# Stage 2: who prepares the attention weight split and rotary tables for each layer, and how the Pool engine's layer loop is arranged

A Trainium2 kernel in raw Bass, reviewed for correctness before it was run.

## The reference

~~~python
import numpy as np
import jax
import jax.numpy as jnp
def _softmax(x, axis=-1):
    return jax.nn.softmax(x, axis=axis)
def _gelu(x):
    return jax.nn.gelu(x, approximate=True)
def _silu(x):
    return jax.nn.silu(x)
def _sigmoid(x):
    return jax.nn.sigmoid(x)
def _layernorm(x, axis=-1, eps=1e-05):
    m = jnp.mean(x, axis=axis, keepdims=True)
    v = jnp.var(x, axis=axis, keepdims=True)
    return (x - m) / jnp.sqrt(v + eps)
def _scatter_add(tgt, idx, src, axis=0):
    return tgt.at[idx].add(src)
def _segment_sum(src, seg, n):
    return jax.ops.segment_sum(src, seg, n)
kernel_name = 'mk_seq_preln_d1_jaxref_r8_a20de1'
def setup_inputs(seed: int=0):
    np.random.seed(seed)
    _w = jnp.asarray
    def _L0_attn_setup():
        import jax, jax.numpy as jnp
        import numpy as np
        B, S, E, H = (4, 256, 128, 16)
        HD = E // H
        key = jax.random.key(seed)
        ks = jax.random.split(key, 9)
        s_in = 1.0 / np.sqrt(E)
        return {'x': jax.random.normal(ks[0], (B, S, E), dtype=jnp.float32), 'Wq': jax.random.normal(ks[1], (E, E), dtype=jnp.float32) * s_in, 'bq': jax.random.normal(ks[2], (E,), dtype=jnp.float32) * 0.01, 'Wk': jax.random.normal(ks[3], (E, E), dtype=jnp.float32) * s_in, 'bk': jax.random.normal(ks[4], (E,), dtype=jnp.float32) * 0.01, 'Wv': jax.random.normal(ks[5], (E, E), dtype=jnp.float32) * s_in, 'bv': jax.random.normal(ks[6], (E,), dtype=jnp.float32) * 0.01, 'Wo': jax.random.normal(ks[7], (E, E), dtype=jnp.float32) * s_in, 'bo': jax.random.normal(ks[8], (E,), dtype=jnp.float32) * 0.01}
    _L0_attn_in = _L0_attn_setup()
    def _L0_ffn_setup():
        import jax, jax.numpy as jnp
        import numpy as np
        DIM = 128
        DEPTH = 6
        HEADS = 16
        DIM_HEAD = 64
        WINDOW = 32
        INNER = HEADS * DIM_HEAD
        DIM_INNER = int(DIM * 4 * 2 / 3)
        QK_SCALE = 8.0
        def shift_tokens(t):
            a, s = jnp.split(t, 2, -1)
            s = jnp.pad(s, ((0, 0), (1, 0), (0, 0)))[:, :-1]
            return jnp.concatenate([a, s], -1)
        def l2norm(t):
            return t / jnp.maximum(jnp.linalg.norm(t, axis=-1, keepdims=True), 1e-12)
        def rotate_half(x):
            x1, x2 = jnp.split(x, 2, -1)
            return jnp.concatenate([-x2, x1], -1)
        def rotary_tables(n):
            half = jnp.arange(0, DIM_HEAD, 2, dtype=jnp.float32)
            inv_freq = 1.0 / 10000.0 ** (half / DIM_HEAD)
            t = jnp.arange(n, dtype=jnp.float32)
            freqs = t[:, None] * inv_freq[None, :]
            freqs = jnp.concatenate([freqs, freqs], -1)
            base_scale = (half + 0.4 * DIM_HEAD) / (1.4 * DIM_HEAD)
            power = (t - n // 2) / (WINDOW // 2)
            scale = base_scale[None, :] ** power[:, None]
            scale = jnp.concatenate([scale, scale], -1)
            return (freqs, scale)
        def local_attention(q, k, v):
            b, h, n, d = q.shape
            w = WINDOW
            nw = n // w
            bq = q.reshape(b, h, nw, w, d)
            bk = k.reshape(b, h, nw, w, d)
            bv = v.reshape(b, h, nw, w, d)
            def look(t):
                p = jnp.pad(t, ((0, 0), (0, 0), (1, 0), (0, 0), (0, 0)))
                return jnp.concatenate([p[:, :, :nw], p[:, :, 1:]], axis=3)
            bk2, bv2 = (look(bk), look(bv))
            seq = jnp.arange(n).reshape(nw, w)
            seq_p = jnp.pad(seq, ((1, 0), (0, 0)), constant_values=-1)
            jt = jnp.concatenate([seq_p[:nw], seq_p[1:]], axis=1)
            it = seq[:, :, None]
            jb = jt[:, None, :]
            mask = (it < jb) | (it > jb + w) | (jb == -1)
            sim = jnp.einsum('bhwie,bhwje->bhwij', bq, bk2) * QK_SCALE
            sim = jnp.where(mask, -jnp.finfo(sim.dtype).max, sim)
            attn = jax.nn.softmax(sim, -1)
            out = jnp.einsum('bhwij,bhwje->bhwie', attn, bv2)
            return out.reshape(b, h, n, d)
        def attn_layer(x, Wqkv, qs, ksc, Wo):
            b, n, _ = x.shape
            qkv = x @ Wqkv
            q, k, v = jnp.split(qkv, 3, -1)
            sh = lambda t: t.reshape(b, n, HEADS, DIM_HEAD).transpose(0, 2, 1, 3)
            q, k, v = (sh(q), sh(k), sh(v))
            q = l2norm(q) * qs
            k = l2norm(k) * ksc
            freqs, scale = rotary_tables(n)
            cos, sin = (jnp.cos(freqs), jnp.sin(freqs))
            q = q * cos * scale + rotate_half(q) * sin * scale
            inv = 1.0 / scale
            k = k * cos * inv + rotate_half(k) * sin * inv
            out = local_attention(q, k, v)
            out = out.transpose(0, 2, 1, 3).reshape(b, n, INNER)
            return out @ Wo
        def ffn_layer(x, g, bln, W1, b1, W2, b2):
            mu = x.mean(-1, keepdims=True)
            var = ((x - mu) ** 2).mean(-1, keepdims=True)
            xn = (x - mu) / jnp.sqrt(var + 1e-05) * g + bln
            hg = xn @ W1 + b1
            a, gate = jnp.split(hg, 2, -1)
            return a * jax.nn.gelu(gate, approximate=False) @ W2 + b2
        key = jax.random.key(seed)
        ks = jax.random.split(key, 8)
        B, N = (2, 256)
        init = lambda k, shape: jax.random.normal(k, shape, jnp.float32) * 0.02
        return {'x': jax.random.normal(ks[0], (B, N, DIM), jnp.float32), 'Wqkv': init(ks[1], (DEPTH, DIM, 3 * INNER)), 'q_scale': jnp.ones((DEPTH, DIM_HEAD), jnp.float32), 'k_scale': jnp.ones((DEPTH, DIM_HEAD), jnp.float32), 'Wo': init(ks[2], (DEPTH, INNER, DIM)), 'ln_g': jnp.ones((DEPTH, DIM), jnp.float32), 'ln_b': jnp.zeros((DEPTH, DIM), jnp.float32), 'W1': init(ks[3], (DEPTH, DIM, 2 * DIM_INNER)), 'b1': jnp.zeros((DEPTH, 2 * DIM_INNER), jnp.float32), 'W2': init(ks[4], (DEPTH, DIM_INNER, DIM)), 'b2': jnp.zeros((DEPTH, DIM), jnp.float32)}
    _L0_ffn_in = _L0_ffn_setup()
    _d = {'L0_attn_x': _L0_attn_in['x'], 'L0_attn_Wq': _L0_attn_in['Wq'], 'L0_attn_bq': _L0_attn_in['bq'], 'L0_attn_Wk': _L0_attn_in['Wk'], 'L0_attn_bk': _L0_attn_in['bk'], 'L0_attn_Wv': _L0_attn_in['Wv'], 'L0_attn_bv': _L0_attn_in['bv'], 'L0_attn_Wo': _L0_attn_in['Wo'], 'L0_attn_bo': _L0_attn_in['bo'], 'L0_ffn_Wqkv': _L0_ffn_in['Wqkv'], 'L0_ffn_q_scale': _L0_ffn_in['q_scale'], 'L0_ffn_k_scale': _L0_ffn_in['k_scale'], 'L0_ffn_Wo': _L0_ffn_in['Wo'], 'L0_ffn_ln_g': _L0_ffn_in['ln_g'], 'L0_ffn_ln_b': _L0_ffn_in['ln_b'], 'L0_ffn_W1': _L0_ffn_in['W1'], 'L0_ffn_b1': _L0_ffn_in['b1'], 'L0_ffn_W2': _L0_ffn_in['W2'], 'L0_ffn_b2': _L0_ffn_in['b2']}
    _x0 = _d['L0_attn_x']
    _d['L0_attn_x'] = jax.random.normal(jax.random.fold_in(jax.random.key(seed), 1), (8, 512, 128), dtype=_x0.dtype)
    del _x0
    return _d
def reference(L0_attn_x, L0_attn_Wq, L0_attn_bq, L0_attn_Wk, L0_attn_bk, L0_attn_Wv, L0_attn_bv, L0_attn_Wo, L0_attn_bo, L0_ffn_Wqkv, L0_ffn_q_scale, L0_ffn_k_scale, L0_ffn_Wo, L0_ffn_ln_g, L0_ffn_ln_b, L0_ffn_W1, L0_ffn_b1, L0_ffn_W2, L0_ffn_b2):
    def _L0_attn_ref(x, Wq, bq, Wk, bk, Wv, bv, Wo, bo):
        import jax, jax.numpy as jnp
        import numpy as np
        B, S, E, H = (4, 256, 128, 16)
        HD = E // H
        b, s, e = x.shape
        q = x @ Wq + bq
        k = x @ Wk + bk
        v = x @ Wv + bv
        def split(t):
            return t.reshape(b, s, H, HD).transpose(0, 2, 1, 3)
        q, k, v = (split(q), split(k), split(v))
        scale = 1.0 / np.sqrt(HD)
        attn = jnp.einsum('bhqd,bhkd->bhqk', q, k) * scale
        causal = jnp.tril(jnp.ones((s, s), dtype=bool))
        attn = jnp.where(causal[None, None], attn, -jnp.inf)
        attn = jax.nn.softmax(attn, axis=-1)
        y = jnp.einsum('bhqk,bhkd->bhqd', attn, v)
        y = y.transpose(0, 2, 1, 3).reshape(b, s, e)
        return y @ Wo + bo
    def _L0_ffn_ref(x, Wqkv, q_scale, k_scale, Wo, ln_g, ln_b, W1, b1, W2, b2):
        import jax, jax.numpy as jnp
        import numpy as np
        DIM = 128
        DEPTH = 6
        HEADS = 16
        DIM_HEAD = 64
        WINDOW = 32
        INNER = HEADS * DIM_HEAD
        DIM_INNER = int(DIM * 4 * 2 / 3)
        QK_SCALE = 8.0
        def shift_tokens(t):
            a, s = jnp.split(t, 2, -1)
            s = jnp.pad(s, ((0, 0), (1, 0), (0, 0)))[:, :-1]
            return jnp.concatenate([a, s], -1)
        def l2norm(t):
            return t / jnp.maximum(jnp.linalg.norm(t, axis=-1, keepdims=True), 1e-12)
        def rotate_half(x):
            x1, x2 = jnp.split(x, 2, -1)
            return jnp.concatenate([-x2, x1], -1)
        def rotary_tables(n):
            half = jnp.arange(0, DIM_HEAD, 2, dtype=jnp.float32)
            inv_freq = 1.0 / 10000.0 ** (half / DIM_HEAD)
            t = jnp.arange(n, dtype=jnp.float32)
            freqs = t[:, None] * inv_freq[None, :]
            freqs = jnp.concatenate([freqs, freqs], -1)
            base_scale = (half + 0.4 * DIM_HEAD) / (1.4 * DIM_HEAD)
            power = (t - n // 2) / (WINDOW // 2)
            scale = base_scale[None, :] ** power[:, None]
            scale = jnp.concatenate([scale, scale], -1)
            return (freqs, scale)
        def local_attention(q, k, v):
            b, h, n, d = q.shape
            w = WINDOW
            nw = n // w
            bq = q.reshape(b, h, nw, w, d)
            bk = k.reshape(b, h, nw, w, d)
            bv = v.reshape(b, h, nw, w, d)
            def look(t):
                p = jnp.pad(t, ((0, 0), (0, 0), (1, 0), (0, 0), (0, 0)))
                return jnp.concatenate([p[:, :, :nw], p[:, :, 1:]], axis=3)
            bk2, bv2 = (look(bk), look(bv))
            seq = jnp.arange(n).reshape(nw, w)
            seq_p = jnp.pad(seq, ((1, 0), (0, 0)), constant_values=-1)
            jt = jnp.concatenate([seq_p[:nw], seq_p[1:]], axis=1)
            it = seq[:, :, None]
            jb = jt[:, None, :]
            mask = (it < jb) | (it > jb + w) | (jb == -1)
            sim = jnp.einsum('bhwie,bhwje->bhwij', bq, bk2) * QK_SCALE
            sim = jnp.where(mask, -jnp.finfo(sim.dtype).max, sim)
            attn = jax.nn.softmax(sim, -1)
            out = jnp.einsum('bhwij,bhwje->bhwie', attn, bv2)
            return out.reshape(b, h, n, d)
        def attn_layer(x, Wqkv, qs, ksc, Wo):
            b, n, _ = x.shape
            qkv = x @ Wqkv
            q, k, v = jnp.split(qkv, 3, -1)
            sh = lambda t: t.reshape(b, n, HEADS, DIM_HEAD).transpose(0, 2, 1, 3)
            q, k, v = (sh(q), sh(k), sh(v))
            q = l2norm(q) * qs
            k = l2norm(k) * ksc
            freqs, scale = rotary_tables(n)
            cos, sin = (jnp.cos(freqs), jnp.sin(freqs))
            q = q * cos * scale + rotate_half(q) * sin * scale
            inv = 1.0 / scale
            k = k * cos * inv + rotate_half(k) * sin * inv
            out = local_attention(q, k, v)
            out = out.transpose(0, 2, 1, 3).reshape(b, n, INNER)
            return out @ Wo
        def ffn_layer(x, g, bln, W1, b1, W2, b2):
            mu = x.mean(-1, keepdims=True)
            var = ((x - mu) ** 2).mean(-1, keepdims=True)
            xn = (x - mu) / jnp.sqrt(var + 1e-05) * g + bln
            hg = xn @ W1 + b1
            a, gate = jnp.split(hg, 2, -1)
            return a * jax.nn.gelu(gate, approximate=False) @ W2 + b2
        for i in range(DEPTH):
            x = attn_layer(shift_tokens(x), Wqkv[i], q_scale[i], k_scale[i], Wo[i]) + x
            x = ffn_layer(shift_tokens(x), ln_g[i], ln_b[i], W1[i], b1[i], W2[i], b2[i]) + x
        return x
    x = L0_attn_x
    x = x + _L0_attn_ref(_layernorm(x, axis=-1), L0_attn_Wq, L0_attn_bq, L0_attn_Wk, L0_attn_bk, L0_attn_Wv, L0_attn_bv, L0_attn_Wo, L0_attn_bo)
    x = x + _L0_ffn_ref(_layernorm(x, axis=-1), L0_ffn_Wqkv, L0_ffn_q_scale, L0_ffn_k_scale, L0_ffn_Wo, L0_ffn_ln_g, L0_ffn_ln_b, L0_ffn_W1, L0_ffn_b1, L0_ffn_W2, L0_ffn_b2)
    return x
_drawn_inputs = setup_inputs
def setup_inputs(seed=0):
    import zlib
    import numpy as np
    out = dict(_drawn_inputs(seed))
    spreads = {'L0_ffn_q_scale': (1.0, 0.6),
     'L0_ffn_k_scale': (1.0, 0.6),
     'L0_ffn_ln_g': (1.0, 0.6),
     'L0_ffn_ln_b': (0.0, 0.8),
     'L0_ffn_b1': (0.0, 0.8),
     'L0_ffn_b2': (0.0, 0.1)}
    factors = {'L0_attn_bq': 29.791,
     'L0_attn_bk': 64.0,
     'L0_attn_bv': 4.838,
     'L0_attn_bo': 5.476,
     'L0_ffn_W1': 3.666,
     'L0_ffn_W2': 3.6}
    for name, (base, spread) in spreads.items():
        noise = np.random.default_rng([zlib.crc32(name.encode()), seed]).standard_normal(out[name].shape)
        drawn = base * np.exp(spread * noise) if base else spread * noise
        out[name] = jnp.asarray(drawn.astype(out[name].dtype))
    for name, factor in factors.items():
        out[name] = (out[name] * factor).astype(out[name].dtype)
    return out
~~~

## The kernel before

This version passed the check below.

Parts that the change does not touch are left out, as marked.

~~~python
from contextlib import ExitStack
import numpy as np
import concourse.bass as bass
from concourse import mybir
F32 = mybir.dt.float32
BF16 = mybir.dt.bfloat16
F32R = mybir.dt.float32r
ACT = mybir.ActivationFunctionType
ALU = mybir.AluOpType
AX = mybir.AxisListType.X
P = 128
NSEQ, SEQ, DIM = 8, 512, 128
TOK = NSEQ * SEQ
HEADS = 16
EPS = 1e-5
HD1, PADH = 8, 32
GROUPS = HEADS * PADH // P
HPG = P // PADH
QB = SEQ // P
UNITS = GROUPS * QB * HPG
SETS = UNITS // HPG
UNIT_LIST = [(g, b, i) for g in range(GROUPS) for b in range(QB) for i in range(HPG)]
TR_LAG, PV_LAG = 4, 7
N_PROBS = 8
WO_AT, RES_LN_AT, X_LN_AT, PREP_AT = 9, 12, 18, 24
PREP_STEP = 3
FIRST_AT, FIRST_STEP = 0, 2
QUERIES, KEYS_OF, VALUES = range(3)
PROJECTIONS = 3 * GROUPS
DIAG_VECTOR, DIAG_POOL = (0, 1, 2), (3,)
DEPTH, HD, WIN = 6, 64, 32
INNER = HEADS * HD
PAIRS = HEADS // 2
HALF_HD = HD // 2
QHEADS = P // HALF_HD
QUADS = HEADS // QHEADS
TOKS = SEQ // 2
STEPS = 2 * QUADS
BLK = 2 * WIN
KEYS = BLK + WIN
NBLK = SEQ // BLK
NB = TOKS // BLK
QK_SCALE = 8.0
DIM_INNER = int(DIM * 4 * 2 / 3)
CHUNKS = [(c, min(P, DIM_INNER - c)) for c in range(0, DIM_INNER, P)]
NC = len(CHUNKS)
MASKED = 1e30
# ... lines 48 to 50 left out
def build_stage1(nc, d, res_sb, u_sb):
    with ExitStack() as st:
        def sb(name, shape, dt=F32):
            return st.enter_context(nc.sbuf_tensor(name, shape, dt))
        def sem(name):
            return st.enter_context(nc.semaphore(name))
        bank = [st.enter_context(nc.psum_tensor(f"s1_bank{i}", [P, 512], F32)) for i in range(8)]
# ... lines 58 to 93 left out
        S = {n: sem("s1_" + n) for n in names}
# ... lines 95 to 102 left out
        def sequences(eng, prepare, unit, finish):
# ... lines 104 to 107 left out
            units(0, 0, first=True)
            with eng.Fori(0, NSEQ // 2 - 1) as pair:
                units(pair * 2 + 1, 1)
                units(pair * 2 + 2, 0)
# ... lines 112 to 136 left out
        def _(sp):
            for dst, src in loads:
                sp.dma_start(dst, src).then_inc(S["loaded"], 16)
            sp.dma_start(res_sb[:, SEQ:], d["x"][:, SEQ:]).then_inc(S["others_loaded"], 16)
        @block.gpsimd
        def _(pool):
            pool.memset(mean_w[:, :], 1.0 / DIM).then_inc(S["const_ready"], 1)
            pool.memset(eps[:, :], EPS).then_inc(S["const_ready"], 1)
            def normalise(s, u):
                n = P * (UNIT_LIST[u][1] + 1)
                pool.wait_ge(S["rden_done"], s * UNITS + (u + 1))
                row = probs[:, u % N_PROBS, 0:n]
                nc.gpsimd.tensor_tensor(row, row, rden[:, u:u + 1].to_broadcast([P, n]), ALU.mult)\
                  .then_inc(S["probs_done"], 1)
            def diag(s, par, h):
                pool.wait_ge(S["q_split"], s * GROUPS + (h // HPG + 1))
                rows = own_rows[:, h % HPG:h % HPG + 1].to_broadcast([P, SEQ])
                nc.gpsimd.tensor_tensor(q_diag[:, par, h, :], q_split[:, :].bitcast(F32), rows, ALU.mult)\
                  .then_inc(S["diag_pool"], 1)
            def prepare(s, par, k):
# ... lines 157 to 176 left out
        def _(act):
# ... lines 178 to 201 left out
            def unit(s, par, t, first, last):
# ... lines 203 to 205 left out
                if of and not on_vector(of[2]):
                    copy_out(act.wait_ge, lambda o, i: nc.scalar.activation(o, i, ACT.Copy), of[0], of[2], first)\
                        .then_inc(S["pt_scalar"], 1)
                if t < UNITS:
# ... lines 210 to 216 left out
                if of and (of[2] + 1) % (QB * HPG) == 0:
                    g = of[2] // (QB * HPG)
                    act.wait_ge(S["pv_done"], of[0] * SETS + (of[2] + 1) // HPG)
                    if g == 0 and not first:
                        act.wait_ge(S["wo_done"], of[0])
                    nc.scalar.activation(y_t[:, g, :], y_bank[:, :], ACT.Copy).then_inc(S["y_ready"], 1)
                if t < UNITS and not first:
                    if t == RES_LN_AT + 1:
# ... lines 225 to 237 left out
        def _(dve):
# ... lines 239 to 241 left out
            def centre(k, src):
                wait(dve, S["ln_xn"], k)
                dve.wait_ge(S["ln_mean"], k + 1)
                nc.vector.tensor_tensor(xc[:, :], src, proj_bank[:, :], ALU.subtract).then_inc(S["ln_xc"], 1)
            def divide(k, dst):
                dve.wait_ge(S["ln_rstd"], k + 1)
# ... lines 248 to 257 left out
            def query_rest(s, g):
                dve.wait_ge(S["q_ready"], s * GROUPS + (g + 1))
                rows = slice(2 * PADH, 3 * PADH)
                nc.vector.tensor_tensor(q_split[rows, :], q_t[rows, :], q_split[rows, :].bitcast(F32), ALU.subtract)\
                  .then_inc(S["q_split"], 1)
            def key_rest(s, par, g):
                dve.wait_ge(S["k_ready"], s * GROUPS + (g + 1))
                rows = slice(PADH, 2 * PADH)
                nc.vector.tensor_tensor(k_t[rows, par, g, :], k_raw[rows, :], k_t[rows, par, g, :].bitcast(F32),
                                        ALU.subtract).then_inc(S["k_split"], 1)
            def values(s, par, b):
                dve.wait_ge(S["proj_done"], s * PROJECTIONS + (3 * b + 3))
# ... lines 270 to 454 left out
V_UNITS = [(half, j) for half in range(2) for j in range(NBLK)]
V_PER_STEP = len(V_UNITS) // STEPS
LAG_MIX, LAG_NORM, LAG_SCORE, LAG_VALUE = 1, 2, 3, 4
WO_STEP = LAG_VALUE
LN_STEP = WO_STEP + 1
POOL_Q = [(head, head // 2) for head in range(1, QHEADS)]
VECTOR_Q = [(0, 0)] + [(head, 1 - head // 2) for head in range(QHEADS)]
LN_SCALE = 2.0 ** 16
NORM_FLOOR = 1e-24
def build_stage2(nc, d, res_sb, u_sb, out, depth):
    with ExitStack() as st:
        def sb(name, shape, dt=F32):
            return st.enter_context(nc.sbuf_tensor(name, shape, dt))
        def sem(name):
            return st.enter_context(nc.semaphore(name))
        proj_ps = st.enter_context(nc.psum_tensor("s2_proj", [P, 2, 2, TOKS], F32))
        bank = [st.enter_context(nc.psum_tensor(f"s2_bank{i}", [P, 512], F32)) for i in range(2, 8)]
        ss_bank, score_bank, v_bank, y_bank = bank[0], bank[1:3], bank[3:5], bank[5]
        up_bank = [tuple(proj_ps[:, i, :, :].rearrange("p a t -> p (a t)") for i in range(2)),
                   (v_bank[0][:, :], v_bank[1][:, :]), (score_bank[0][:, :], score_bank[1][:, :])]
        w_high = sb("s2_w_high", [P, QUADS * 4 * P + INNER], F32R)
        w_rest = sb("s2_w_rest", [P, QUADS * 4 * P + INNER], F32R)
        wqk = [w[:, 0:QUADS * 4 * P].rearrange("p (a b n) -> p a b n", a=QUADS, b=4) for w in (w_high, w_rest)]
        wv = [w[:, QUADS * 4 * P:] for w in (w_high, w_rest)]
        wo = sb("s2_wo", [P, PAIRS, DIM])
        qk_scale = sb("s2_qk_scale", [P, 4])
# ... lines 481 to 508 left out
        y_t = sb("s2_y", [P, PAIRS, SEQ])
        w_raw = y_t[:, :, :].rearrange("p a t -> p (a t)")[:, 0:QUADS * 4 * P + INNER]
        xf = sb("s2_xf", [P, SEQ])
        xc = sb("s2_xc", [P, SEQ])
# ... lines 513 to 516 left out
        hid = [[v_flat[:, c * SEQ:(c + 1) * SEQ] for c in range((par + 1) * NC, (par + 2) * NC)] for par in range(2)]
        names = ("const_in consts cast zeroed attn_w ffn_w tables w_high w_rest xs_in xs_high xs_rest proj_done sq_done sqadd_done prod_done "
                 "add_done ss_done guard_done log_done inv_done norm_done qd_done score_done max_done exp_done "
                 "rden_done probs_done tr_done pt_done v_mm v_done pv_done y_done wo_done attn_res "
                 "xf_in f_mean f_xc f_sq f_var f_log f_rstd f_xn f_xa f_up f_gate f_hid f_down ffn_res "
                 "sum_done stored").split()
        S = {n: sem("s2_" + n) for n in names}
        N_ATTN_DMA, N_FFN_DMA = 6, 3
        NQP = len(POOL_Q)
        block = st.enter_context(nc.Block())
        def seq_of(t, s):
            return t[:, bass.ds(s * SEQ, SEQ)]
        def steps(eng, l, body):
            for p in range(STEPS):
                body(l, 0, p, True)
            with eng.Fori(1, NSEQ) as s:
                for p in range(STEPS):
                    body(l, s, p, False)
# ... lines 535 to 546 left out
        def _(sp):
# ... lines 548 to 552 left out
            def layer(l, first):
# ... lines 554 to 556 left out
                if not first:
                    sp.wait_ge(S["attn_res"], l * NSEQ)
                for dst, src in ((w_raw[:, 0:QUADS * 4 * P], of_layer("f_wqk")),
                                 (w_raw[:, QUADS * 4 * P:], of_layer("f_wv")),
                                 (wo[:, :, :].rearrange("p a n -> p (a n)"), of_layer("f_wo")),
                                 (qk_scale[:, :], of_layer("f_qk_scale")),
                                 (rot_cos[:, :, 0, :], d["c_cos"]), (rot_sin[:, :, 0, :], d["c_sin"])):
                    sp.dma_start(dst, src).then_inc(S["attn_w"], 16)
                def shifted(s):
                    at = s * SEQ if isinstance(s, int) else sp.snap(s * SEQ)
# ... lines 567 to 581 left out
                for dst, src in ((w1[:, :], of_layer("f_w1")),
                                 (w2[:, :, :].rearrange("p a n -> p (a n)"), of_layer("f_w2")),
                                 (vec[:, :], of_layer("f_vec"))):
                    sp.dma_start(dst, src).then_inc(S["ffn_w"], 16)
                with sp.Fori(1, NSEQ) as s:
                    shifted(s)
                    shifted_ffn(s - 1)
                shifted_ffn(NSEQ - 1)
            layer(0, True)
            if depth > 1:
                with sp.Fori(1, depth) as l:
                    layer(l, False)
            sp.wait_ge(S["sum_done"], 1)
# ... lines 595 to 609 left out
                                     inv_norm[src, par, 1, :], ALU.mult)
        def copy_out(eng_wait, copy, n, p, first):
            m = n - LAG_VALUE
            if not (first and p == LAG_VALUE):
                eng_wait(S["pv_done"], m)
            for h in range(2):
                eng_wait(S["tr_done"], 2 * m + (h + 1))
                copy(probs_t[0:KEYS, h, :, :, :].rearrange("p b h q -> p (b h q)"), score_bank[h][0:KEYS, :])\
                    .then_inc(S["pt_done"], 1)
        @block.gpsimd
        def _(pool):
            pool.memset(xs_raw[:, 0:WIN + 1], 0.0).then_inc(S["zeroed"], 1)
            pool.memset(xf[:, 0:1], 0.0).then_inc(S["zeroed"], 1)
            pool.memset(k_t[:, :, :, 0:WIN], 0.0).then_inc(S["zeroed"], 1)
            pool.memset(q_diag[:, :, :, :, :, :].rearrange("p a b c h q -> p (a b c h q)"), 0.0).then_inc(S["consts"], 1)
            pool.memset(mean_w[:, :], 1.0 / DIM).then_inc(S["consts"], 1)
            pool.memset(eps[:, :], EPS).then_inc(S["consts"], 1)
            pool.memset(ln_shift[:, :], 0.5 * float(np.log(LN_SCALE))).then_inc(S["consts"], 1)
            pool.wait_ge(S["consts"], 4)
            def step(l, s, p, first):
                n = step_no(l, s, p)
                def rotate(half):
                    par = place(p, LAG_MIX)[2]
                    nc.gpsimd.tensor_tensor(rotated[:, par, :, half, :], rotated[:, par, :, half, :],
                                            by_sin[:, :, 1 - half, :], (ALU.subtract, ALU.add)[half])\
                      .then_inc(S["add_done"], 1)
                def normalise(h, written):
                    m, par = n - LAG_SCORE, place(p, LAG_SCORE)[2]
                    if written is not None:
                        pool.wait_ge(S["qd_done"], written)
                    pool.wait_ge(S["rden_done"], 2 * m + (h + 1))
                    part = probs[:, par, h, :, :]
                    by = rden[:, par, h, :].unsqueeze(2).to_broadcast([P, NB, KEYS])
                    nc.gpsimd.tensor_tensor(part, part, by, ALU.mult).then_inc(S["probs_done"], 1)
                norm, score = live(s, p, LAG_NORM, first), live(s, p, LAG_SCORE, first)
                mix = live(s, p, LAG_MIX, first)
                if p == 0 and live(s, p, 0, first):
                    pool.wait_ge(S["xs_high"], l * NSEQ + s + 1)
                    nc.gpsimd.tensor_tensor(xs_rest[:, :], xs_raw[:, :], xs_high[:, :].bitcast(F32), ALU.subtract)\
                      .then_inc(S["xs_rest"], 1)
                written = NQP * (n - LAG_NORM + 1) if norm else None
                if mix:
                    m = n - LAG_MIX
                    pool.wait_ge(S["sq_done"], m + 1)
                    nc.gpsimd.tensor_tensor(sq[:, :, 0, :], sq[:, :, 0, :], sq[:, :, 1, :], ALU.add)\
                      .then_inc(S["sqadd_done"], 1)
                if norm:
                    m = n - LAG_NORM
                    pool.wait_ge(S["inv_done"], m + 1)
                    pool.wait_ge(S["add_done"], 2 * m + 2)
                    if not (first and p < LAG_NORM + 2):
                        pool.wait_ge(S["score_done"], 2 * m - 2)
                    pool.wait_ge(S["add_done"], 2 * m + 2)
                    if mix:
                        pool.wait_ge(S["sqadd_done"], m + 2)
                    else:
                        pool.wait_ge(S["probs_done"], 2 * (n - LAG_SCORE))
                    for i, (head, half) in enumerate(POOL_Q):
                        if i:
                            pool.wait_ge(S["qd_done"], NQP * m + i)
                        write_q(nc.gpsimd, p, head, half).then_inc(S["qd_done"], 1)
                if score:
                    normalise(0, written)
                    normalise(1, None)
                if mix:
                    if norm and not score:
                        pool.wait_ge(S["qd_done"], written)
                    m = n - LAG_MIX
                    pool.wait_ge(S["prod_done"], 2 * m + 2)
                    rotate(0)
                    rotate(1)
            with pool.Fori(0, depth) as l:
                pool.wait_ge(S["attn_w"], l * (16 * N_ATTN_DMA) + 16 * N_ATTN_DMA)
                for half in (1, 0):
                    for i in range(2):
                        by = qk_scale[:, 2 * i + half:2 * i + half + 1].to_broadcast([P, SEQ])
                        for t in (rot_cos, rot_sin):
                            nc.gpsimd.tensor_tensor(t[:, i, half, :], t[:, i, 0, :], by, ALU.mult)\
                              .then_inc(S["tables"], 1)
                    if half:
                        pool.wait_ge(S["tables"], l * 8 + 4)
                nc.gpsimd.tensor_copy(w_high[:, :], w_raw).then_inc(S["w_high"], 1)
                pool.wait_ge(S["w_high"], l + 1)
                nc.gpsimd.tensor_tensor(w_rest[:, :], w_raw, w_high[:, :].bitcast(F32), ALU.subtract)\
                  .then_inc(S["w_rest"], 1)
                steps(pool, l, step)
        @block.scalar
        def _(act):
            act.wait_ge(S["consts"], 4)
            def v_unit(l, s, p, i):
                q = p * V_PER_STEP + i
                half, j = V_UNITS[q]
                act.wait_ge(S["v_mm"], (l * NSEQ + s) * len(V_UNITS) + (q + 1))
                nc.scalar.activation(v[0:KEYS, half, j, :], v_bank[i][0:KEYS, :], ACT.Copy).then_inc(S["v_done"], 1)
            def centred_square(f):
                act.wait_ge(S["f_xc"], f + 1)
                nc.scalar.activation(rstd[:, :], xc[:, :], ACT.Square).then_inc(S["f_sq"], 1)
            def inverse_std(f):
                act.wait_ge(S["f_var"], f + 1)
                nc.scalar.activation(rstd[:, :], ss_bank[:, :], ACT.Ln, bias=eps[:, 0:1]).then_inc(S["f_log"], 1)
                act.wait_ge(S["f_log"], f + 1)
                nc.scalar.activation(rstd[:, :], rstd[:, :], ACT.Exp, scale=-0.5).then_inc(S["f_rstd"], 1)
            def step(l, s, p, first):
                n = step_no(l, s, p)
                full = live(s, p, 0, first)
                if p == 0:
                    act.preload_act_table_set("natural_log_exp_and_others")
                f = l * NSEQ + s - 1
                ln = full and not first
                if live(s, p, LAG_VALUE, first) and p > 0:
                    copy_out(act.wait_ge, lambda o, i: nc.scalar.activation(o, i, ACT.Copy), n, p, first)
                if full and p == 0:
                    act.wait_ge(S["xs_in"], (l * NSEQ + s) * 32 + 32)
                    if not first:
                        act.wait_ge(S["proj_done"], n)
                    nc.scalar.activation(xs_high[:, :], xs_raw[:, :], ACT.Copy).then_inc(S["xs_high"], 1)
                if full and p > 0:
                    v_unit(l, s, p, 0)
                if live(s, p, LAG_NORM, first):
                    m, par = n - LAG_NORM, place(p, LAG_NORM)[2]
                    act.wait_ge(S["guard_done"], m + 1)
                    nc.scalar.activation(inv_norm[:, par, :, :], inv_norm[:, par, :, :], ACT.Ln, scale=LN_SCALE)\
                      .then_inc(S["log_done"], 1)
                    act.wait_ge(S["log_done"], m + 1)
                    nc.scalar.activation(inv_norm[:, par, :, :], inv_norm[:, par, :, :], ACT.Exp, scale=-0.5,
                                         bias=ln_shift[:, 0:1]).then_inc(S["inv_done"], 1)
                if ln and p == LN_STEP + 1:
                    centred_square(f)
                if ln and p == LN_STEP + 2:
                    inverse_std(f)
                if live(s, p, LAG_SCORE, first):
                    m, par = n - LAG_SCORE, place(p, LAG_SCORE)[2]
                    if not (first and p < LAG_SCORE + 2):
                        act.wait_ge(S["tr_done"], 2 * m - 2)
                    for h in range(2):
                        act.wait_ge(S["max_done"], 2 * m + (h + 1))
                        for b in range(NB):
                            last = nc.scalar.activation(probs[:, par, h, b, :],
                                                        score_bank[h][:, b * KEYS:(b + 1) * KEYS], ACT.Exp,
                                                        scale=-1.0, bias=neg_max[:, par, h, b:b + 1],
                                                        accum_out=den[:, par, h, b:b + 1])
                        last.then_inc(S["exp_done"], 1)
                if full and p == 0:
                    v_unit(l, s, p, 0)
                if full:
                    v_unit(l, s, p, 1)
                if full:
                    act.wait_ge(S["proj_done"], n + 1)
                    if not (first and p == 0):
                        act.wait_ge(S["ss_done"], n)
                    nc.scalar.activation(sq[:, :, :, :], proj_ps[:, :, :, :], ACT.Square)\
                      .then_inc(S["sq_done"], 1)
                if live(s, p, LAG_VALUE, first):
                    m = n - LAG_VALUE
                    quad, half, _ = place(p, LAG_VALUE)
                    act.wait_ge(S["pv_done"], m + 1)
                    if p == LAG_VALUE and not first:
                        act.wait_ge(S["wo_done"], l * NSEQ + s)
                    nc.scalar.activation(y_t[:, 2 * quad:2 * quad + 2, half * TOKS:(half + 1) * TOKS],
                                         y_bank[:, :].rearrange("p (a t) -> p a t", a=2), ACT.Copy)\
                      .then_inc(S["y_done"], 1)
            def ffn_gate(f):
                for c, (_, m) in enumerate(CHUNKS):
                    act.wait_ge(S["f_up"], f * NC + (c + 1))
                    nc.scalar.activation(gate[c][0:m, :], up_bank[c][1][0:m, :], ACT.Gelu,
                                         bias=vec[0:m, 2 + NC + c:3 + NC + c]).then_inc(S["f_gate"], 1)
            with act.Fori(0, depth) as l:
                steps(act, l, step)
                act.wait_ge(S["ffn_w"], l * (16 * N_FFN_DMA) + 16 * N_FFN_DMA)
                f = l * NSEQ + NSEQ - 1
                ffn_gate(l * NSEQ)
                ffn_gate(l * NSEQ + 1)
                centred_square(f)
                ffn_gate(l * NSEQ + 2)
                inverse_std(f)
                ffn_gate(l * NSEQ + 3)
                with act.Fori(4, NSEQ) as s:
                    ffn_gate(l * NSEQ + s)
        @block.vector
        def _(dve):
            dve.wait_ge(S["const_in"], 48)
            nc.vector.tensor_copy(ident_b[:, :], ident[:, :]).then_inc(S["cast"], 1)
            nc.vector.tensor_copy(band_b[:, :, :].rearrange("p a k -> p (a k)"),
                                  by_sin[:, :, :, :].rearrange("p a b t -> p (a b t)")[:, 0:2 * NB * KEYS])\
              .then_inc(S["cast"], 1)
            dve.wait_ge(S["consts"], 4)
            dve.wait_ge(S["cast"], 2)
            def centre(f):
                dve.wait_ge(S["f_mean"], f + 1)
                nc.vector.tensor_tensor(xc[:, :], xf[:, :], ss_bank[:, :], ALU.subtract).then_inc(S["f_xc"], 1)
            def divide(l, s):
                f = l * NSEQ + s
                dve.wait_ge(S["f_rstd"], f + 1)
                nc.vector.tensor_tensor(xc[:, :], xc[:, :], rstd[:, :], ALU.mult).then_inc(S["f_xn"], 1)
            def scale_shift(l, s):
                f = l * NSEQ + s
                dve.wait_ge(S["ffn_w"], l * (16 * N_FFN_DMA) + 16 * N_FFN_DMA)
                dve.wait_ge(S["f_xn"], f + 1)
                nc.vector.tensor_scalar(seq_of(xa, s), xc[:, :], ln_g, ln_b, ALU.mult, ALU.add).then_inc(S["f_xa"], 1)
            def ffn_hidden(f, par):
                for c, (_, m) in enumerate(CHUNKS):
                    dve.wait_ge(S["f_gate"], f * NC + (c + 1))
                    nc.vector.scalar_tensor_tensor(hid[par][c][0:m, :], up_bank[c][0][0:m, :], vec[0:m, 2 + c:3 + c],
                                                   gate[c][0:m, :], ALU.add, ALU.mult).then_inc(S["f_hid"], 1)
            def step(l, s, p, first):
                n = step_no(l, s, p)
                ln = live(s, p, 0, first) and not first
                if ln and p == LN_STEP + 1:
                    centre(l * NSEQ + s - 1)
                norm, score = live(s, p, LAG_NORM, first), live(s, p, LAG_SCORE, first)
                def least(h):
                    m, par = n - LAG_SCORE, place(p, LAG_SCORE)[2]
                    dve.wait_ge(S["score_done"], 2 * m + (h + 1))
                    nc.vector.tensor_reduce(neg_max[:, par, h, :],
                                            score_bank[h][:, 0:NB * KEYS].rearrange("p (b k) -> p b k", k=KEYS),
                                            AX, ALU.min).then_inc(S["max_done"], 1)
                def inverse_sum(h):
                    m, par = n - LAG_SCORE, place(p, LAG_SCORE)[2]
                    dve.wait_ge(S["exp_done"], 2 * m + (h + 1))
                    nc.vector.reciprocal(rden[:, par, h, :], den[:, par, h, :]).then_inc(S["rden_done"], 1)
                if score:
                    least(0)
                if norm:
                    m = n - LAG_NORM
                    dve.wait_ge(S["inv_done"], m + 1)
                    dve.wait_ge(S["add_done"], 2 * m + 2)
                    if not (first and p < LAG_NORM + 2):
                        dve.wait_ge(S["score_done"], 2 * m - 2)
                    for c in range(2):
                        write_k(nc.vector, p, 0, c)
                if score:
                    least(1)
                if norm:
                    for c in range(2):
                        write_k(nc.vector, p, 1, c)
                if ln and p == LN_STEP + 2:
                    divide(l, s - 1)
                if score:
                    inverse_sum(0)
                if norm:
                    for head, c in VECTOR_Q[:2]:
                        write_q(nc.vector, p, head, c)
                if ln and p == LN_STEP + 2:
                    scale_shift(l, s - 1)
                if score:
                    inverse_sum(1)
                if norm:
                    for head, c in VECTOR_Q[2:]:
                        last = write_q(nc.vector, p, head, c)
                    last.then_inc(S["norm_done"], 1)
                if live(s, p, LAG_MIX, first):
                    m, par = n - LAG_MIX, place(p, LAG_MIX)[2]
                    dve.wait_ge(S["ss_done"], m + 1)
                    if not (first and p < LAG_MIX + 2):
                        dve.wait_ge(S["norm_done"], m - 1)
                        dve.wait_ge(S["qd_done"], NQP * (m - 1))
                    nc.vector.tensor_scalar(inv_norm[:, par, :, :].rearrange("p a t -> p (a t)"), ss_bank[:, :],
                                            NORM_FLOOR, None, ALU.max).then_inc(S["guard_done"], 1)
                if live(s, p, 0, first) and p == STEPS - 1:
                    copy_out(dve.wait_ge, nc.vector.tensor_copy, n + 1, 0, False)
                if live(s, p, 0, first):
                    _, half, par = place(p, 0)
                    toks = slice(half * TOKS, (half + 1) * TOKS)
                    dve.wait_ge(S["sq_done"], n + 1)
                    if not (first and p < 2):
                        dve.wait_ge(S["norm_done"], n - 1)
                        dve.wait_ge(S["qd_done"], NQP * (n - 1))
                    nc.vector.tensor_tensor(rotated[:, par, :, :, :], proj_ps[:, :, :, :], rot_cos[:, :, :, toks],
                                            ALU.mult).then_inc(S["prod_done"], 1)
                    if not (first and p == 0):
                        dve.wait_ge(S["add_done"], 2 * n)
                    nc.vector.tensor_tensor(by_sin[:, :, :, :], proj_ps[:, :, :, :], rot_sin[:, :, :, toks],
                                            ALU.mult).then_inc(S["prod_done"], 1)
                if s is NSEQ and p == WO_STEP:
                    ffn_hidden(l * NSEQ, 0)
                if not first and p == WO_STEP:
                    r = l * NSEQ + s
                    dve.wait_ge(S["wo_done"], r)
                    nc.vector.tensor_tensor(seq_of(u_sb, s - 1), y_bank[:, :], seq_of(u_sb, s - 1), ALU.add)\
                      .then_inc(S["attn_res"], 1)
            def ffn_add(f, s):
                dve.wait_ge(S["f_down"], f + 1)
                nc.vector.scalar_tensor_tensor(seq_of(u_sb, s), y_bank[:, :], b2, seq_of(u_sb, s),
                                               ALU.add, ALU.add).then_inc(S["ffn_res"], 1)
            with dve.Fori(0, depth) as l:
                dve.wait_ge(S["tables"], l * 8 + 8)
                steps(dve, l, step)
                ffn_hidden(l * NSEQ + 1, 1)
                ffn_add(l * NSEQ, 0)
                centre(l * NSEQ + NSEQ - 1)
                ffn_hidden(l * NSEQ + 2, 0)
                ffn_add(l * NSEQ + 1, 1)
                divide(l, NSEQ - 1)
                scale_shift(l, NSEQ - 1)
                ffn_hidden(l * NSEQ + 3, 1)
                ffn_add(l * NSEQ + 2, 2)
                with dve.Fori(2, NSEQ // 2) as s2:
                    for par in range(2):
                        f = l * NSEQ + s2 * 2 + par
                        ffn_hidden(f, par)
                        ffn_add(f - 1, s2 * 2 + par - 1)
                ffn_add(l * NSEQ + NSEQ - 1, NSEQ - 1)
            dve.wait_ge(S["ffn_res"], depth * NSEQ)
            nc.vector.tensor_tensor(res_sb[:, :], res_sb[:, :], u_sb[:, :], ALU.add).then_inc(S["sum_done"], 1)
        @block.tensor
        def _(pe):
            pe.wait_ge(S["const_in"], 48)
            pe.wait_ge(S["consts"], 4)
            pe.wait_ge(S["cast"], 2)
            def v_unit(l, s, p, i, first):
                q = p * V_PER_STEP + i
                half, j = V_UNITS[q]
                if not (first and p == 0):
                    pe.wait_ge(S["v_done"], (l * NSEQ + s) * len(V_UNITS) + (q - V_PER_STEP + 1))
                toks, cols = slice(j * BLK, j * BLK + KEYS), slice(half * (INNER // 2), (half + 1) * (INNER // 2))
                out_ps = v_bank[i][0:KEYS, :]
                nc.tensor.matmul(out_ps, xs_high[:, toks], wv[0][:, cols], start=True, stop=False)
                nc.tensor.matmul(out_ps, xs_high[:, toks], wv[1][:, cols], start=False, stop=False)
                nc.tensor.matmul(out_ps, xs_rest[:, toks], wv[0][:, cols], start=False, stop=True)\
                  .then_inc(S["v_mm"], 1)
            def ffn_mean(f):
                pe.wait_ge(S["xf_in"], f * 32 + 32)
                nc.tensor.matmul(ss_bank[:, :], mean_w[:, :], xf[:, :], start=True, stop=True).then_inc(S["f_mean"], 1)
            def ffn_var(f):
                pe.wait_ge(S["f_sq"], f + 1)
                nc.tensor.matmul(ss_bank[:, :], mean_w[:, :], rstd[:, :], start=True, stop=True)\
                  .then_inc(S["f_var"], 1)
            def ffn_up(f, s, c):
                at, m = CHUNKS[c]
                for i in range(2):
                    last = nc.tensor.matmul(up_bank[c][i][0:m, :], w1[:, i * DIM_INNER + at:i * DIM_INNER + at + m],
                                            seq_of(xa, s), start=True, stop=True)
                last.then_inc(S["f_up"], 1)
            def step(l, s, p, first):
                n = step_no(l, s, p)
                full = live(s, p, 0, first)
                if full and p > 0:
                    v_unit(l, s, p, 0, first)
                if live(s, p, LAG_SCORE, first):
                    m = n - LAG_SCORE
                    quad, half, par = place(p, LAG_SCORE)
                    pe.wait_ge(S["norm_done"], m + 1)
                    pe.wait_ge(S["qd_done"], NQP * (m + 1))
                    for h in range(2):
                        if not (first and p == LAG_SCORE):
                            pe.wait_ge(S["pt_done"], 2 * m + (h - 1))
                        nc.tensor.matmul(score_bank[h][:, 0:NB * KEYS], ident_b[:, :], band_b[:, half, :],
                                         start=True, stop=False, skip_group_check=True)
                        for b in range(NB):
                            at = half * TOKS + b * BLK
                            last = nc.tensor.matmul(
                                score_bank[h][:, b * KEYS:(b + 1) * KEYS],
                                q_diag[:, par, h, b, :, :].rearrange("p h q -> p (h q)"),
                                k_t[:, quad % 2, h, at:at + KEYS], start=False, stop=(b == NB - 1),
                                skip_group_check=True)
                        last.then_inc(S["score_done"], 1)
# ... lines 966 to 1061 left out
            def ffn_step(f, s, par, first=False):
# ... lines 1063 to 1066 left out
                ffn_down(f - 1, 1 - par, first)
            with pe.Fori(0, depth) as l:
                pe.wait_ge(S["attn_w"], l * (16 * N_ATTN_DMA) + 16 * N_ATTN_DMA)
                pe.wait_ge(S["w_rest"], l + 1)
                steps(pe, l, step)
                f = l * NSEQ + NSEQ - 1
                ffn_step(l * NSEQ + 1, 1, 1, True)
# ... lines 1074 to 1076 left out
                ffn_step(l * NSEQ + 3, 3, 1)
                with pe.Fori(2, NSEQ // 2) as s2:
                    for par in range(2):
                        ffn_step(l * NSEQ + s2 * 2 + par, s2 * 2 + par, par)
                ffn_down(l * NSEQ + NSEQ - 1, 1)
def program(nc, d, out, depth=DEPTH):
    with ExitStack() as ctx:
        res_sb = ctx.enter_context(nc.sbuf_tensor("res", [P, TOK], F32))
        u_sb = ctx.enter_context(nc.sbuf_tensor("u", [P, TOK], F32))
        build_stage1(nc, d, res_sb, u_sb)
        build_stage2(nc, d, res_sb, u_sb, out, depth)
def shape_constants():
    f32 = np.float32
# ... lines 1090 to 1104 left out
    band = np.tile(band[None, :, None, None, :], (2, 1, 2, NB, 1))
# ... lines 1106 to 1114 left out
def lay_out(i):
# ... lines 1116 to 1119 left out
    def four_times(w):
        w = w.reshape(w.shape[0], GROUPS, 1, HPG * HD1)
        return np.tile(w, (1, 1, P // (HPG * HD1), 1)).reshape(w.shape[0], GROUPS * P)
# ... lines 1123 to 1126 left out
    def four(s, half):
        return np.tile(s[:, half * HALF_HD:(half + 1) * HALF_HD], (1, QHEADS))
# ... lines 1129 to 1150 left out
def kernel(**inputs):
    import concourse.bacc as bacc
    from concourse.bass_utils import run_bass_kernel_spmd
    arrays = lay_out(inputs)
    nc = bacc.Bacc("TRN2", target_bir_lowering=False, num_devices=1)
    d = {k: nc.dram_tensor(k, a.shape, mybir.dt.from_np(a.dtype), kind="ExternalInput").ap() for k, a in arrays.items()}
    out = nc.dram_tensor("out", (P, TOK), F32, kind="ExternalOutput").ap()
# ... lines 1158 to 1161 left out
~~~

## The change

At the start of stage 2, Pool used to scale the rotary tables and then split the attention weights into a high part and a rest, one after the other, before any projection could begin. For the first layer the split now goes to the idle engines: ScalarE rounds `w_raw` into `w_high` and VectorE subtracts to form `w_rest`, while Pool scales the tables. Pool still prepares tables and split for each later layer, at the end of the previous layer's trip. Its last layer is taken out of the loop so that it does not wait for weights that never come.

~~~diff
--- before.py
+++ after.py
@@ -677,9 +677,9 @@
                     m = n - LAG_MIX
                     pool.wait_ge(S["prod_done"], 2 * m + 2)
                     rotate(0)
                     rotate(1)
-            with pool.Fori(0, depth) as l:
+            def tables(l):
                 pool.wait_ge(S["attn_w"], l * (16 * N_ATTN_DMA) + 16 * N_ATTN_DMA)
                 for half in (1, 0):
                     for i in range(2):
                         by = qk_scale[:, 2 * i + half:2 * i + half + 1].to_broadcast([P, SEQ])
@@ -687,13 +687,18 @@
                             nc.gpsimd.tensor_tensor(t[:, i, half, :], t[:, i, 0, :], by, ALU.mult)\
                               .then_inc(S["tables"], 1)
                     if half:
                         pool.wait_ge(S["tables"], l * 8 + 4)
-                nc.gpsimd.tensor_copy(w_high[:, :], w_raw).then_inc(S["w_high"], 1)
-                pool.wait_ge(S["w_high"], l + 1)
-                nc.gpsimd.tensor_tensor(w_rest[:, :], w_raw, w_high[:, :].bitcast(F32), ALU.subtract)\
-                  .then_inc(S["w_rest"], 1)
-                steps(pool, l, step)
+            tables(0)
+            if depth > 1:
+                with pool.Fori(0, depth - 1) as l:
+                    steps(pool, l, step)
+                    tables(l + 1)
+                    nc.gpsimd.tensor_copy(w_high[:, :], w_raw).then_inc(S["w_high"], 1)
+                    pool.wait_ge(S["w_high"], l + 2)
+                    nc.gpsimd.tensor_tensor(w_rest[:, :], w_raw, w_high[:, :].bitcast(F32), ALU.subtract)\
+                      .then_inc(S["w_rest"], 1)
+            steps(pool, depth - 1, step)
         @block.scalar
         def _(act):
             act.wait_ge(S["consts"], 4)
             def v_unit(l, s, p, i):
@@ -772,8 +777,10 @@
                 for c, (_, m) in enumerate(CHUNKS):
                     act.wait_ge(S["f_up"], f * NC + (c + 1))
                     nc.scalar.activation(gate[c][0:m, :], up_bank[c][1][0:m, :], ACT.Gelu,
                                          bias=vec[0:m, 2 + NC + c:3 + NC + c]).then_inc(S["f_gate"], 1)
+            act.wait_ge(S["attn_w"], 16 * N_ATTN_DMA)
+            nc.scalar.activation(w_high[:, :], w_raw, ACT.Copy).then_inc(S["w_high"], 1)
             with act.Fori(0, depth) as l:
                 steps(act, l, step)
                 act.wait_ge(S["ffn_w"], l * (16 * N_FFN_DMA) + 16 * N_FFN_DMA)
                 f = l * NSEQ + NSEQ - 1
@@ -890,8 +897,12 @@
             def ffn_add(f, s):
                 dve.wait_ge(S["f_down"], f + 1)
                 nc.vector.scalar_tensor_tensor(seq_of(u_sb, s), y_bank[:, :], b2, seq_of(u_sb, s),
                                                ALU.add, ALU.add).then_inc(S["ffn_res"], 1)
+            dve.wait_ge(S["attn_w"], 16 * N_ATTN_DMA)
+            dve.wait_ge(S["w_high"], 1)
+            nc.vector.tensor_tensor(w_rest[:, :], w_raw, w_high[:, :].bitcast(F32), ALU.subtract)\
+              .then_inc(S["w_rest"], 1)
             with dve.Fori(0, depth) as l:
                 dve.wait_ge(S["tables"], l * 8 + 8)
                 steps(dve, l, step)
                 ffn_hidden(l * NSEQ + 1, 1)
~~~

## The check

The check is the build for the chip, then a run in the instruction-level simulator with its race detector on. The run must end, and the outputs must be finite and agree with the reference within bounds. The ways it can end:

A. it passes
B. a data race: two accesses to the same memory (SBUF, PSUM or DRAM) that nothing orders, a PSUM bank conflict among them
C. a semaphore race: a wait that different increments can meet, or an increment or clear that is not ordered with a wait and can change what the wait sees
D. deadlock or hang: instructions wait on each other for ever, whether the build finds the cycle, the simulator stops, or the run times out
E. NaN or inf turns up in an output or on the way
F. wrong values: finite, but they differ from the reference by more than the check allows
G. a read of memory that was never written or still holds another tile's data, or an access out of bounds
H. the build refuses the kernel: no space, an operand or instruction that the hardware rules do not allow, or a check of the builder such as low-precision accumulation
I. the chip stops the program with an error

## The review, before the run

**Trips and counts, depth 6.** Pool runs `tables(0)`, then five trips (l = 0..4) of `steps(l)`, `tables(l + 1)` and a split, then `steps(pool, 5, step)`. That is six steps, six table sets and five Pool splits.
- `tables`: 8 increments per layer, 48 in all. The inner wait becomes (l+1)·8+4 for later layers, and VectorE waits `l * 8 + 8`. These match.
- `w_high`: ScalarE makes it 1 and Pool makes it 2..6. VectorE waits for 1. Pool waits `l + 2` just after its own increment of trip l, which needs ScalarE's one plus l+1 of Pool's. This matches.
- `w_rest`: VectorE makes it 1 and Pool makes it 2..6. PE waits `l + 1` at layer l, up to 6. This matches.
- `attn_w`: each layer adds 6·16 = 96. The new waits use 96, the full total of layer 0. Layer 1's loads start only after `attn_res` reaches 8, so partial completions cannot mix.

**Semaphores with two incrementing engines (least trusted place).** Pool's first `w_high` increment must not satisfy VectorE's wait for 1, nor may its first `w_rest` increment satisfy PE's. Pool reaches both only after `steps(0)`, which needs `sq_done`. That needs PE's projections, which follow `pe.wait_ge(S["w_rest"], l + 1)`. That increment follows VectorE's wait on ScalarE's increment. Every Pool increment is therefore causally after the earlier waits. `pt_done` is already shared by ScalarE and VectorE in the passing version.

**`w_raw`, which aliases `y_t`.** ScalarE and VectorE read it after all six loads. The first `y_t` write is ScalarE's copy after `pv_done`, hence after PE's `w_rest` wait and after VectorE's read. The next overwrite is SP's load, behind `attn_res` ≥ 8. VectorE increments that later in its own order, and it had already waited on ScalarE's `w_high`. Both reads are closed.

**`w_high` and `w_rest`.** VectorE reads `w_high` after `dve.wait_ge(S["w_high"], 1)`. PE's `w_rest` wait covers both buffers. Pool rewrites them for layer l+1 after the `attn_w` wait in `tables(l + 1)`, which is behind all attention residuals of layer l. PE's reads are finished by then, the same order as before.

**Rotary tables and `qk_scale`.** Pool's order of steps(l), then tables(l+1), is that of the old loop. VectorE still waits on `tables` itself, so nothing depended on `w_rest` implying tables ready in layer 0.

**Stage boundary.** ScalarE now writes `w_high` early, but Pool's opening memsets and SP's loads already wrote stage-2 SBUF without a stage-1 wait. The passing version therefore already needs the block boundary to order the stages.

**Deadlock.** SP's layer-0 weight loads do not need `attn_res`. ScalarE needs `consts` and `attn_w`, VectorE adds `w_high`, and PE needs `w_rest`. There is no cycle. Peeling the last layer removes what would be a wait for 672 on a semaphore that ends at 576.

**Build rules.** `w_high` is 4·4·128 + 1024 = 3072 columns of SBUF, within ScalarE's limits. `ACT.Copy` into a high part and a VectorE subtract into F32R both have precedents (`xs_high`, `q_split`). The subtract's SBUF operands all start at partition 0. No PSUM is touched.

**Activation tables.** The new Copy precedes the set preload. The Trainium skill page "ScalarE: Activation LUTs" lists copy among the filler functions in every set, and the preload in `step` still comes before Ln and Exp.

**Peeled steps.** With l = 5, `step_no` and the waits mix an integer with the loop register. SP's `layer(0, True)` already runs with an integer layer, and `first` is still decided within each layer. The largest `qd_done` threshold is about 3·384 = 1152, reached before too.

**Numerics.** The rest is computed from the actually rounded high part, so any small rounding difference between engines is compensated.

Chances: A 92%, B 2%, C 2%, D 1%, E 0.5%, F 0.5%, G 0.5%, H 1%, I 0.5%.

Forecast: A

## The result

The version passed the check.

## Which parts matter

Each of these was run through the same check:

- the change without its part at lines 691 to 695 (from `nc.gpsimd.tensor_copy(w_high[:, :], w_raw).then_inc(S["w_high"], 1)`) of the kernel before: deadlocked ("DeadlockException: Deadlock detected! / simulate(): machine quiescent with 41 timeline(s) still parked — deadlock: /   core 0 I-10424: parked on DeviceAcquire { device: Engine { engine: PE, component: WAIT_STAGE }, role: OTHER, parts: DeviceParts { mask: 65535, mode: 0 } }")
- the change without its part at lines 776 to 776 (from `with act.Fori(0, depth) as l:`) of the kernel before: deadlocked ("DeadlockException: Deadlock detected! / simulate(): machine quiescent with 8 timeline(s) still parked — deadlock: /   core 0 I-10649: parked on SemWait { wait: SyncWait { sync_type: semaphore, id: 138, ant_name: Some("s2_w_high"), wait_mode: sem_ge_imm, wait_value: Some(1), wait_reg: None }, receive_overhead_ns: 7 }")
- the change without its part at lines 894 to 894 (from `with dve.Fori(0, depth) as l:`) of the kernel before: deadlocked ("DeadlockException: Deadlock detected! / simulate(): machine quiescent with 10 timeline(s) still parked — deadlock: /   core 0 I-10664: parked on SemWait { wait: SyncWait { sync_type: semaphore, id: 144, ant_name: Some("s2_sq_done"), wait_mode: sem_ge_reg, wait_value: None, wait_reg: Some("DVE_tmp_10661") }, receive_overhead_ns: 7 }")

## Why

The change holds because each wait it moves or adds is met by exactly one chain of increments. Two of the three runs with a part left out test the chain through `w_high` and `w_rest` directly.

**Two engines increment `w_high` and `w_rest`.** ScalarE makes `w_high` 1 ahead of its layer loop. VectorE waits with `dve.wait_ge(S["w_high"], 1)`, subtracts, and makes `w_rest` 1. PE waits `pe.wait_ge(S["w_rest"], l + 1)` before its first step. In Pool's order, the first split comes after `steps(pool, 0, step)`. Those steps wait on `sq_done`, which ScalarE raises after waits on PE's `v_mm` and `proj_done`. No Pool increment can therefore meet either first wait.

- Without ScalarE's copy, the run deadlocked with a wait for 1 on `s2_w_high` still parked. VectorE's wait stands ahead of its subtract. Pool's increment stands behind steps that need PE, and PE stands behind `w_rest`.
- Without VectorE's part, the run deadlocked with VectorE parked on `s2_sq_done`. PE's wait on `w_rest` precedes its steps, and the only other increment is Pool's, behind those same steps.

Had Pool been able to reach its increment early, these runs would not have stopped there.

**Pool's own wait.** After the copy in trip l, `w_high` is 1 + (l + 1), so `pool.wait_ge(S["w_high"], l + 2)` is met only by that copy. The old `l + 1` would already hold before the copy and would order nothing ahead of the subtract (not run).

**`w_raw` is a view of `y_t`.** ScalarE and VectorE read it after `act.wait_ge(S["attn_w"], 16 * N_ATTN_DMA)` and the same wait on VectorE, so all six loads have landed. ScalarE's first write of `y_t` follows `pv_done`, hence PE's `w_rest` wait, hence VectorE's read. SP's next load stands behind `sp.wait_ge(S["attn_res"], l * NSEQ)`, at least 8, and VectorE raises that later in its own order.

**Rewriting `w_high` and `w_rest`.** Pool does it for layer l + 1 after the `attn_w` wait in `tables(l + 1)`. SP issues those loads only after every attention residual of layer l, by which time PE has finished its projections of that layer.

**The peeled layer.** Over six layers `attn_w` reaches 6 · 96 = 576. A loop that kept `tables(l + 1)` in its last trip would wait for 672 and hang (not run). The tables count stays 8 per layer, so VectorE's `l * 8 + 8` is met.

**What the first run shows.** Restoring the old lines 691 to 695 keeps the split and `steps` inside `def tables(l)`, and nothing calls it. Pool then does no layer work, and VectorE's wait on `tables` can never be met. The tool text names only a PE wait stage. The run shows that Pool's calls are needed. It does not isolate the peel or the `l + 2`.

**Numerics.** `w_rest` is computed from the rounded bits of `w_high` through `bitcast(F32)`, so it absorbs how ScalarE rounds. The passing comparison agrees.

The evidence does not show whether the change saves time, nor how the two stages are ordered. On the second point, the clean race check is all there is.

## On a chip

The first `ACT.Copy` now runs ahead of `preload_act_table_set` in stage 2. The Trainium skill page "ScalarE: Activation LUTs" puts copy in every shipped set, so the chip should compute it under whichever set is active, but no chip run shows it. ScalarE's rounding to float32r on silicon rests on nothing shown, although the rest term would absorb a difference.

## The review in hindsight

The forecast was right. The deciding step was the paragraph on semaphores with two incrementing engines. It traced Pool's first increment back through `sq_done` and PE's projections to `pe.wait_ge(S["w_rest"], l + 1)`, and so ruled out a wait met by the wrong engine. The runs without ScalarE's and without VectorE's part confirm that chain, since both stop where it predicts.

The count of 576 against 672 for the last layer is sound but no run isolates it. The stage boundary was closed by analogy with writes already present in the passing version, which is weaker than a quoted line; the pass supports it. No real flaw appears.

## What to carry to other kernels

When the first trip's work moves to other engines and shares a semaphore with the later trips, trace the later engine's first increment back to the early wait. Check that this increment cannot happen before the wait is met; if so, leaving out the early increment should deadlock, as it did here. Recount every threshold of the rotated loop, above all the wait right after the engine's own increment. Check also that the last trip does not wait for data that nobody sends.
